# A change to a kernel

A Trainium2 kernel in raw Bass for eight cores. Each change is traced through the code before it is run; then its result is given, and at the end why.

## The inputs

From the reference program:

~~~python
kernel_name = 'mk_seq_preln_d1_jaxref_2048_5c7816'
def setup_inputs(seed: int = 0):
    np.random.seed(seed)
    _w = jnp.asarray
    def _L0_attn_setup():
        import jax, jax.numpy as jnp
        import numpy as np
        B, S, H = (2, 2048, 2048)
        NH, HD = (16, H // 16)
        WINDOW = 1024
        THETA = 10000.0
        EPS = 1e-06
        def rmsnorm(x, w):
            var = jnp.mean(jnp.square(x), axis=-1, keepdims=True)
            return x * jax.lax.rsqrt(var + EPS) * w
        def rope(x, cos, sin):
            d2 = x.shape[-1] // 2
            x1, x2 = (x[..., :d2], x[..., d2:])
            c = cos[None, :, None, :]
            s = sin[None, :, None, :]
            return jnp.concatenate([x1 * c - x2 * s, x2 * c + x1 * s], axis=-1)
        key = jax.random.key(seed)
        k1, k2, k3 = jax.random.split(key, 3)
        sc = 1.0 / np.sqrt(H)
        return {'hidden_states': jax.random.normal(k1, (B, S, H), dtype=jnp.float32), 'Wqkv': jax.random.normal(k2, (H, 3 * H), dtype=jnp.float32) * sc, 'q_norm_w': jnp.ones((H,), dtype=jnp.float32), 'k_norm_w': jnp.ones((H,), dtype=jnp.float32), 'Wo': jax.random.normal(k3, (H, H), dtype=jnp.float32) * sc}
    _L0_attn_in = _L0_attn_setup()
    def _L0_ffn_setup():
        import jax, jax.numpy as jnp
        import numpy as np
        def ternary_quantize(t, threshold, scale):
            return jnp.where(t > threshold, scale, jnp.where(t < -threshold, -scale, 0.0)).astype(t.dtype)
        key = jax.random.key(seed)
        k1, k2, k3 = jax.random.split(key, 3)
        B, S, D = (4, 4096, 2048)
        x = jax.random.normal(k1, (B, S, D), dtype=jnp.float32)
        weight = jax.random.normal(k2, (D, D), dtype=jnp.float32) * 0.02
        rram_variation = jax.random.normal(k3, (D, D), dtype=jnp.float32) * 0.05
        return {'x': x, 'weight': weight, 'rram_variation': rram_variation}
    _L0_ffn_in = _L0_ffn_setup()
    _d = {
        "L0_attn_hidden_states": _L0_attn_in["hidden_states"],
        "L0_attn_Wqkv": _L0_attn_in["Wqkv"],
        "L0_attn_q_norm_w": _L0_attn_in["q_norm_w"],
        "L0_attn_k_norm_w": _L0_attn_in["k_norm_w"],
        "L0_attn_Wo": _L0_attn_in["Wo"],
        "L0_ffn_weight": _L0_ffn_in["weight"],
        "L0_ffn_rram_variation": _L0_ffn_in["rram_variation"],
    }
    _x0 = _d["L0_attn_hidden_states"]
    _d["L0_attn_hidden_states"] = jax.random.normal(jax.random.fold_in(jax.random.key(seed), 1), (1, 8192, 2048), dtype=_x0.dtype)
    del _x0
    return _d
~~~

## The kernel

This version passes the check below. Parts that the changes do not touch are left out, as marked.

~~~python
import numpy as np
import ml_dtypes
import concourse.bass as bass
import concourse.mybir as mybir
from concourse.bass_utils import run_bass_kernel_spmd
F32 = mybir.dt.float32
BF16 = mybir.dt.bfloat16
AF = mybir.ActivationFunctionType
ALU = mybir.AluOpType
bfdt = ml_dtypes.bfloat16
NCORES = 8
S, D = 8192, 2048
NH = 16
NT = 16
NQ = 8
LN_EPS = 1e-5
RMS_EPS = 1e-6
THETA = 10000.0
NEG = -1e30
V0, Q0, K0, V1, V2, V3, END = 0, 16, 48, 112, 128, 144, 160
BLOCKS = ([(8, V0, Q0)] + [(c, Q0 + 8 * c, Q0 + 8 * (c + 1)) for c in range(4)]
          + [(4 + c, K0 + 16 * c, K0 + 16 * (c + 1)) for c in range(4)]
          + [(9, V1, V2), (10, V2, V3), (11, V3, END)])
HEADS = [12, 13, 14, 15, 0, 1, 2, 3, 4, 5, 6, 7, 8, 9, 10, 11]
POS = {h: p for p, h in enumerate(HEADS)}
VLAG = 1
NSTEP = NH * NQ
NPAIR = NSTEP // 2
NFF = 64
NFF_B = 44
NFF_K = 56
FF_LATE = {6: 56, 7: 57, 8: 58, 9: 59, 15: 60, 16: 61, 17: 62, 18: 63}
FF_AT = {}
ROPEQ_AT = {}
# ... lines 35 to 49 left out
def build_nc():
    nc = bass.Bass("TRN2", target_bir_lowering=False)
    x_d = nc.dram_tensor("x_all", [NT * 128, D], F32, kind="ExternalInput").ap()
    wqkv_d = nc.dram_tensor("wqkv", [12, 128, 8192], F32, kind="ExternalInput").ap()
    wo_d = nc.dram_tensor("wo", [4, 128, 8192], F32, kind="ExternalInput").ap()
    wfT_d = nc.dram_tensor("wfT", [4, 128, 8192], F32, kind="ExternalInput").ap()
    rrT_d = nc.dram_tensor("rrT", [4, 128, 8192], F32, kind="ExternalInput").ap()
    qkw_d = nc.dram_tensor("qkw", [128, 2 * NH], F32, kind="ExternalInput").ap()
    cos_d = nc.dram_tensor("cosT", [128, 2048], F32, kind="ExternalInput").ap()
    sin_d = nc.dram_tensor("sinT", [128, 2048], F32, kind="ExternalInput").ap()
    role_d = nc.dram_tensor("role", [1, 1], mybir.dt.int32, kind="ExternalInput").ap()
    mask_d = nc.dram_tensor("mask", [128, 1280], BF16, kind="ExternalInput").ap()
    y_d = nc.dram_tensor("y", [NQ * 128, D], F32, kind="ExternalOutput").ap()
    vhbm = nc.dram_tensor("vhbm", [3, 128, 8192], BF16, kind="Internal").ap()
    qhbm = nc.dram_tensor("qhbm", [NH, 128, 1024], BF16, kind="Internal").ap()
    ffhbm = nc.dram_tensor("ffhbm", [4, 128, 8192], BF16, kind="Internal").ap()
    ident_dram = nc.inline_tensor(np.eye(128, dtype=bfdt), name="ident_c")
    ones_dram = nc.inline_tensor(np.ones((128, 128), dtype=bfdt), name="ones_c")
    bias_np = np.tile(np.array([LN_EPS, RMS_EPS, 128.0 * RMS_EPS], dtype=np.float32)[None, :], (128, 1))
    bias_dram = nc.inline_tensor(bias_np, name="bias_c")
    def sb(name, shape, dtype):
        return nc.alloc_sbuf_tensor(name, shape, dtype).ap()
    RA = sb("RA", [128, 32768], BF16)
    RB = sb("RB", [128, 32768], BF16)
    RC = sb("RC", [128, 16384], BF16)
    RW = sb("RW", [128, 16384], BF16)
    stg = sb("stg", [128, 4096], BF16)
    sq = sb("sq", [128, 1024], F32)
    tmp = sb("tmp", [128, 1024], BF16)
    ident = sb("ident", [128, 128], BF16)
# ... lines 80 to 92 left out
    ps = nc.alloc_psum_tensor("ps", [128, 4096], F32).ap()
    psb = ps.bitcast(BF16)
# ... lines 95 to 97 left out
    RA32, RB32, RC32, RW32 = (r.bitcast(F32) for r in (RA, RB, RC, RW))
    stg32 = stg.bitcast(F32)
    def xslot(t):
        return RB32[:, 2048 * (t % 4):2048 * (t % 4 + 1)]
    def xln(t):
        return RB[:, 16384 + 2048 * (t % 2):16384 + 2048 * (t % 2 + 1)]
    def xlnT(d, tok, n):
        return RA[:, 2048 * d + tok:2048 * d + tok + n]
    def rows(region, width, off, stride, n, m):
        return bass.AP(region.tensor, off, [[width, 128], [stride, n], [1, m]])
    def bank(b):
        return ps[:, 512 * b:512 * (b + 1)]
    def bankb(b, n):
        return psb[:, 1024 * b:1024 * b + n]
    def vbank(g):
        return bank({END - 6: 5, END - 5: 6, END - 4: 5, END - 3: 6, END - 2: 7, END - 1: 7}.get(g, g % 3))
    def wslot(b):
        return RW[:, 8192 * (b % 2):8192 * (b % 2 + 1)]
    def kT(h, tok, n):
        return RB[:, 2048 * h + tok:2048 * h + tok + n]
    def qT(p, tok, n):
        return RC[:, 1024 * p + tok:1024 * p + tok + n]
    def vstg(n):
        return stg[:, 512 * (n % 4):512 * (n % 4 + 1)]
    QACC = [3, 4]
    KACC = [6, 7, 3, 4]
    ONESB = [5, 5, 5, 6, 7, 3]
# ... lines 125 to 128 left out
    k_hl = ([tmp[:, 512 * i:512 * (i + 1)] for i in range(2)] + [sq.bitcast(BF16)[:, 1024 + 512 * i:1536 + 512 * i] for i in range(2)]
# ... lines 130 to 133 left out
    def sqs(n):
        return sq[:, 512 * (n % 2):512 * (n % 2 + 1)]
    def fw(k):
        if k < NFF_B // 2:
            return RB32[:, 12288 + 1024 * (k % 2):12288 + 1024 * (k % 2 + 1)]
        return RC32[:, 4096 + 1024 * (k % 2):4096 + 1024 * (k % 2 + 1)]
    def fr(k):
        if k < NFF_B // 2:
            return RB32[:, 14336 + 1024 * (k % 2):14336 + 1024 * (k % 2 + 1)]
        return RC32[:, 6144 + 1024 * (k % 2):6144 + 1024 * (k % 2 + 1)]
    def fo(u):
        if u >= NFF_K:
            return stg[:, 2048 + 512 * (u % 4):2048 + 512 * (u % 4 + 1)]
        return stg[:, 512 * (u % 8):512 * (u % 8 + 1)]
    mask_first, mask_last, mask_all = RW[:, 0:128], RW[:, 128:256], RW[:, 256:1280]
    def sm(n):
        c = 640 + 1152 * (n % 2)
        return RW32[:, c:c + 1152]
    sqb = sq.bitcast(BF16)
    def place(n, l):
        if n % 2 == 0:
            return 8 if l == 4 else l - (l > 4)
        return 0 if l == 4 else l + (l < 4)
    def prob(n):
        if n % 7 == 2:
            return stg[:, 2560:3712]
        if n % 7 == 3:
            return sqb[:, 0:1152]
        o = (5888, 7040, 0, 0, 10752, 11904, 13056)[n % 7]
        return RW[:, o:o + 1152]
    def pT_place(m):
        return (stg, 4096, 0) if m % 2 == 0 else (RW, 16384, 8192)
    def pT_even(m):
        r, w, o = pT_place(m)
        return rows(r, w, o, 256, 8, 128)
    def pT_odd_words(m):
        r, w, o = pT_place(m)
        return rows(stg32 if w == 4096 else RW32, w // 2, (o + 384) // 2, 128, 8, 64)
    def pT_ninth_words(m):
        r, w, o = pT_place(m)
        return rows(stg32 if w == 4096 else RW32, w // 2, (o + 2048) // 2, 192, 2, 64)
    def pT_in(m, u):
        r, w, o = pT_place(m)
        c0, c1 = (0, 128) if u == 0 else (128, 256) if u == 9 else (0, 256)
        return r[:, o + 256 * u + c0:o + 256 * u + c1]
    VBASE = [0, 8192, 24576]
    def vtile(h, t):
        c, o = h // 4, 128 * (h % 4)
        if c == 3:
            return RC[:, 8192 + 512 * t + o:8192 + 512 * t + o + 128]
        return RA[:, VBASE[c] + 512 * t + o:VBASE[c] + 512 * t + o + 128]
    def scores(n):
        return ps[:, 0:1152] if n % 2 == 0 else ps[:, 1408:2560]
    WOB = [24576, 0, 8192, 16384]
    def x2(j, c0, n):
        return RA32[:, 2048 * j + c0:2048 * j + c0 + n]
    def xq(j):
        return stg[:, 2048 * (j % 2):2048 * (j % 2 + 1)]
    def ffw(c, d):
        if c < 2:
            return RW[:, 8192 * c + 512 * d:8192 * c + 512 * (d + 1)]
        return RB[:, 8192 * (c - 2) + 512 * d:8192 * (c - 2) + 512 * (d + 1)]
    def sem(name):
        return nc.alloc_semaphore(name)
# ... lines 198 to 202 left out
    pj_mm, pj_free = sem("pj_mm"), sem("pj_free")
    v0_spill = [sem(f"v0_spill{i}") for i in range(4)]
    v_spill = [sem(f"v_spill{i}") for i in range(4)]
# ... lines 206 to 218 left out
    q_back = [sem(f"q_back{i}") for i in range(2)]
    v_back = [sem(f"v_back{i}") for i in range(3)]
    s_mm, s_max, p_exp, p_rcp, p_out = (sem(n) for n in ("s_mm", "s_max", "p_exp", "p_rcp", "p_out"))
    even_pe, odd_pe, ninth_pe, even_out, odd_out, ninth_out, pv_mm, o_out = (
        sem(n) for n in ("even_pe", "odd_pe", "ninth_pe", "even_out", "odd_out", "ninth_out", "pv_mm", "o_out"))
    wo_in = [sem(f"wo_in{i}") for i in range(4)]
    xr_in = [sem(f"xr_in{i}") for i in range(8)]
    ff_back = [sem(f"ff_back{i}") for i in range(4)]
    wo_mm, x2_out, l2_bn, l2_aggr, l2_std, l2_thr, l2_gt, xq_out = (
        sem(n) for n in ("wo_mm", "x2_out", "l2_bn", "l2_aggr", "l2_std", "l2_thr", "l2_gt", "xq_out"))
# ... lines 229 to 231 left out
    with nc.Block() as block:
        @block.sync
        def _(e):
            e.dma_start(out=bias[:], in_=bias_dram.ap()).then_inc(c_in[0], 16)
            e.dma_start(out=role[:], in_=role_d).then_inc(c_in[4], 16)
            e.dma_start(out=xslot(0), in_=x_d[0:128, :]).then_inc(x_in[0], 16)
            e.dma_start(out=ident[:], in_=ident_dram.ap()).then_inc(c_in[1], 16)
            e.dma_start(out=xslot(1), in_=x_d[128:256, :]).then_inc(x_in[1], 16)
            e.dma_start(out=ones[:], in_=ones_dram.ap()).then_inc(c_in[2], 16)
            e.wait_ge(w_in[0][2], 16)
# ... lines 242 to 247 left out
            def ff_load(k):
                c, i = divmod(k, 8)
                if k >= 2:
                    e.wait_ge(ff_out, 2 * k - 2)
                e.dma_start(out=fw(k), in_=wfT_d[c][:, 1024 * i:1024 * (i + 1)]).then_inc(fw_in[k % 2], 16)
                e.dma_start(out=fr(k), in_=rrT_d[c][:, 1024 * i:1024 * (i + 1)]).then_inc(fr_in[k % 2], 16)
# ... lines 254 to 257 left out
            for g in range(Q0, V1):
# ... lines 259 to 261 left out
                for u in FF_AT.get(g, []):
# ... lines 263 to 266 left out
                    if u % 4 == 3:
                        q = u // 4
                        e.wait_ge(ff_out, u + 1)
                        e.dma_start(out=ffhbm[q // 4][:, 2048 * (q % 4):2048 * (q % 4 + 1)],
                                    in_=stg[:, 2048 * (q % 2):2048 * (q % 2 + 1)]).then_inc(ff_spill[q % 2], 16)
                if g in ROPEQ_AT:
                    p = ROPEQ_AT[g]
                    if p >= 4:
                        e.wait_ge(q_rope, p + 1)
                        e.dma_start(out=qhbm[p], in_=qT(p, 0, 1024)).then_inc(q_spill[p // 8], 16)
            e.wait_ge(ff_out, NFF_K)
            for g in range(V1, V3):
                c, t = 1 + (g - V1) // 16, g % 16
                if g < V1 + 4:
                    s = slice(512 * t, 512 * (t + 1))
                    e.dma_start(out=k_rawc[:, s], in_=cos_d[:, s]).then_inc(ktab_in[t], 16)
                    e.dma_start(out=k_raws[:, s], in_=sin_d[:, s]).then_inc(ktab_in[t], 16)
                e.wait_ge(pj_free, g + 1)
                e.dma_start(out=vhbm[c][:, 512 * t:512 * (t + 1)], in_=vstg(g)).then_inc(v_spill[g % 4], 16)
            e.wait_ge(pj_mm, V3)
            e.dma_start(out=RW[:, 0:1280], in_=mask_d).then_inc(mask_in, 16)
            e.wait_ge(k_rope, 32)
            e.dma_start(out=rows(RC, 16384, 4096, 1024, 4, 1024),
                        in_=bass.AP(qhbm.tensor, 4 * 131072, [[1024, 128], [131072, 4], [1, 1024]])).then_inc(q_back[0], 16)
            e.wait_ge(pj_mm, END)
            for i in range(4):
                e.wait_ge(v0_spill[i], 16 * 4)
                e.wait_ge(v_spill[i], 16 * 8)
            for c, n in ((0, 4), (1, 18)):
                e.wait_ge(pv_mm, n)
                e.dma_start(out=RA[:, VBASE[c]:VBASE[c] + 8192], in_=vhbm[c]).then_inc(v_back[c], 16)
            e.wait_ge(pv_mm, 32)
            e.dma_start(out=rows(RC, 16384, 8192, 1024, 8, 1024),
                        in_=bass.AP(qhbm.tensor, 8 * 131072, [[1024, 128], [131072, 8], [1, 1024]])).then_inc(q_back[1], 16)
            e.wait_ge(pv_mm, 48)
            e.dma_start(out=RA[:, VBASE[2]:VBASE[2] + 8192], in_=vhbm[2]).then_inc(v_back[2], 16)
            for j in (4, 5):
                e.dma_start(out=x2(j, 0, 2048), in_=x_d[1024 + 128 * j:1152 + 128 * j, :]).then_inc(xr_in[j], 16)
            for c, j0 in ((0, 0), (1, 2), (2, 6)):
                e.wait_ge(pv_mm, 64 + 32 * c)
                for j in (j0, j0 + 1):
                    e.dma_start(out=x2(j, 0, 2048), in_=x_d[1024 + 128 * j:1152 + 128 * j, :]).then_inc(xr_in[j], 16)
            for i in range(2):
                e.wait_ge(ff_spill[i], 16 * 7)
                e.wait_ge(ffl_spill[i], 16)
            e.dma_start(out=RW[:, 0:8192], in_=ffhbm[0]).then_inc(ff_back[0], 16)
            e.dma_start(out=RW[:, 8192:16384], in_=ffhbm[1]).then_inc(ff_back[1], 16)
            for j in range(NQ):
                e.wait_ge(xq_out, j + 1)
                e.dma_start_transpose(out=rows(RC, 16384, 128 * j, 1024, 16, 128), in_=xq(j)).then_inc(xq_T[j % 2], 16)
            e.wait_ge(wo_mm, 32)
            e.dma_start(out=RB[:, 0:8192], in_=ffhbm[2]).then_inc(ff_back[2], 16)
            e.dma_start(out=RB[:, 8192:16384], in_=ffhbm[3]).then_inc(ff_back[3], 16)
            for n in range(32):
                c, j = divmod(n, NQ)
                e.wait_ge(y_res, n + 1)
                e.dma_start(out=y_d[128 * j:128 * (j + 1), 512 * c:512 * (c + 1)],
                            in_=sq[:, 512 * (n % 2):512 * (n % 2 + 1)]).then_inc(y_out[n % 2], 16)
            e.wait_ge(y_out[0], 16 * 16)
            e.wait_ge(y_out[1], 16 * 16)
        @block.gpsimd
        def _(e):
# ... lines 329 to 348 left out
            def ffl_load(k):
                c, i = divmod(k, 8)
                e.dma_start(out=fw(k), in_=wfT_d[c][:, 1024 * i:1024 * (i + 1)]).then_inc(fwl_in[k % 2], 16)
                e.dma_start(out=fr(k), in_=rrT_d[c][:, 1024 * i:1024 * (i + 1)]).then_inc(frl_in[k % 2], 16)
            def ffl_store(q):
                e.wait_ge(ff_out, 4 * q + 4)
                e.dma_start(out=ffhbm[q // 4][:, 2048 * (q % 4):2048 * (q % 4 + 1)],
                            in_=stg[:, 2048:4096]).then_inc(ffl_spill[q % 2], 16)
# ... lines 357 to 364 left out
            def wo_load(c, k):
                e.dma_start(out=RB[:, WOB[c] + 2048 * k:WOB[c] + 2048 * (k + 1)],
                            in_=wo_d[c][:, 2048 * k:2048 * (k + 1)]).then_inc(wo_in[c], 16)
            for n in range(NSTEP):
# ... lines 369 to 371 left out
                if n >= 36 and n % 32 in (4, 8, 12, 16):
                    c = n // 32 - 1
                    e.wait_ge(s_mm, 32 * (c + 1))
                    wo_load(c, n % 32 // 4 - 1)
                if n in (106, 114, 122):
                    k = (n - 106) // 8
                    e.wait_ge(s_mm, 8 * (13 + k))
                    wo_load(3, k)
            e.wait_ge(s_mm, NSTEP)
            wo_load(3, 3)
        @block.tensor
        def _(e):
            e.wait_ge(c_in[1], 16)
            def w_wait(b, k):
                e.wait_ge(w_in[b % 2][k], 16 * (b // 2 + 1))
            def bank_free(g):
                if g >= 3:
                    e.wait_ge(pj_free, g - 2)
            def v_group(b, g, t):
                if g < END - 6:
                    bank_free(g)
                elif g == END - 6:
                    e.wait_ge(rms_std, 6)
                elif g in (END - 4, END - 3):
                    e.wait_ge(pj_free, g - 1)
                elif g == END - 1:
                    e.wait_ge(pj_free, g)
                for d in range(16):
                    if t == 0 and d % 4 == 0:
                        w_wait(b, d // 4)
                    m = e.matmul(vbank(g), xlnT(d, 128 * t, 128), wslot(b)[:, 512 * d:512 * (d + 1)],
                                 start=(d == 0), stop=(d == 15))
                m.then_inc(pj_mm, 1)
            def qk_group(b, g, hh, tok, first):
                bank_free(g)
                for d in range(16):
                    if first and d % 4 == 0:
                        w_wait(b, d // 4)
                    m = e.matmul(bank(g % 3), wslot(b)[:, 512 * d + 128 * hh:512 * d + 128 * (hh + 1)],
                                 xlnT(d, tok, 512), start=(d == 0), stop=(d == 15))
                m.then_inc(pj_mm, 1)
            def sum_rows(n, hl):
                if n == 0:
                    e.wait_ge(c_in[2], 16)
                e.wait_ge(hl_out, 2 * (n + 1))
                if n in (1, 2):
                    e.wait_ge(rms_std, n)
                e.matmul(bank(ONESB[n]), ones[:], hl[0], start=True, stop=False)
                e.matmul(bank(ONESB[n]), ones[:], hl[1], start=False, stop=True).then_inc(ones_mm, 1)
            e.wait_ge(c_in[4], 16)
            has_halo = e.value_load(role[0:1, 0:1])
            def program(halo):
# ... lines 424 to 459 left out
                def q_ap(n):
                    p, j = divmod(n, NQ)
                    return qT(p, 128 * j, 128)
                def s_part(n, base, k0, k1):
                    p, j = divmod(n, NQ)
                    cut = min(max(NQ - j, k0), k1) if not halo else k0
                    masked = [(0, mask_first)] if k0 == 0 and cut == 0 else []
                    if k1 == 9:
                        masked.append((8, mask_last))
                    if cut > k0:
                        m = e.matmul(ps[:, base + 128 * k0:base + 128 * cut], ident[:], mask_all[:, 0:128 * (cut - k0)],
                                     start=True, stop=cut == k1)
                    if cut < k1:
                        m = e.matmul(ps[:, base + 128 * cut:base + 128 * k1], q_ap(n), kT(HEADS[p], 128 * (j + cut), 128 * (k1 - cut)),
                                     start=cut == k0, stop=not masked)
                    for i, (u, mask) in enumerate(masked):
                        m = e.matmul(ps[:, base + 128 * u:base + 128 * (u + 1)], ident[:], mask, start=False, stop=i == len(masked) - 1)
                    return m
                def s_ready(n):
                    p, j = divmod(n, NQ)
                    if j == 0:
                        e.wait_ge(k_rope, 2 * (p + 1))
                    if n == 32:
                        e.wait_ge(q_back[0], 16)
                    if n == 64:
                        e.wait_ge(q_back[1], 16)
                def s_wide(n):
                    if n % 2:
                        s_ready(n)
                    if n % 2 == 0:
                        s_part(n, 0, 0, 4)
                        s_part(n, -128, 5, 9).then_inc(s_mm, 1)
                    else:
                        s_part(n, 1536, 0, 4)
                        s_part(n, 1408, 5, 9)
                def s_last(n):
                    if n % 2 == 0:
                        s_ready(n)
                        s_part(n, 512, 4, 5)
                    else:
                        s_part(n, 896, 4, 5).then_inc(s_mm, 1)
                e.wait_ge(mask_in, 16)
                e.wait_ge(pj_free, END - 6)
                def wo_part(n, p0, p1):
                    j, c = divmod(n, 4)
                    for p in range(p0, p1):
                        h = HEADS[p]
                        m = e.matmul(bank(n % 4), qT(p, 128 * j, 128), RB[:, WOB[c] + 512 * h:WOB[c] + 512 * (h + 1)],
                                     start=(p == 0), stop=(p == NH - 1))
                    if p1 == NH:
                        m.then_inc(wo_mm, 1)
                def pv_part(m):
                    p, j = divmod(2 * m, NQ)
                    e.wait_ge(even_out, m + 1)
                    e.wait_ge(odd_out, m + 1)
                    e.wait_ge(ninth_out, m + 1)
                    if m in (16, 32, 48):
                        e.wait_ge(v_back[m // 16 - 1], 16)
                    if m % 2 == 0 and m >= 2:
                        e.wait_ge(o_out, m // 2)
                    for u in (1, 0, 9, 2, 3, 4, 5, 6, 7, 8):
                        c0, c1 = (0, 128) if u == 0 else (128, 256) if u == 9 else (0, 256)
                        o = 3584 + 256 * (m % 2)
                        mm = e.matmul(ps[:, o + c0:o + c1], vtile(HEADS[p], j + u), pT_in(m, u), start=u == 1, stop=u == 8)
                    mm.then_inc(pv_mm, 2)
                def t_tile(col, n, l):
                    b = 128 * place(n, l)
                    return e.transpose(psb[:, col:col + 128], prob(n)[:, b:b + 128], ident[:])
                def t_even(m):
                    e.wait_ge(p_out, 2 * m + 1)
                    if m == 0:
                        e.wait_ge(pj_free, END - 3)
                    else:
                        e.wait_ge(ninth_out, m)
                    for l in range(8):
                        mm = t_tile(5120 + 128 * l, 2 * m, l)
                    mm.then_inc(even_pe, 1)
                def t_ninth(m):
                    e.wait_ge(p_out, 2 * m + 2)
                    e.wait_ge(even_out, m + 1)
                    t_tile(5120, 2 * m, 8)
                    t_tile(5248, 2 * m + 1, 8).then_inc(ninth_pe, 1)
                def t_odd(m):
                    if m == 0:
                        e.wait_ge(pj_free, END - 2)
                    else:
                        e.wait_ge(odd_out, m)
                    for l in range(8):
                        mm = t_tile(6144 + 128 * l, 2 * m + 1, l)
                    mm.then_inc(odd_pe, 1)
                def attention():
                    s_last(0)
                    s_wide(0)
                    s_wide(1)
                    v_group(11, END - 4, NT - 4)
                    for k in range(NPAIR + 4):
                        i = 2 * k
                        if i < NSTEP:
                            e.wait_ge(s_max, i + 1)
                            if i + 2 < NSTEP:
                                s_last(i + 2)
                            s_last(i + 1)
                            if i + 2 < NSTEP:
                                s_wide(i + 2)
                        if k < 2:
                            v_group(11, END - 3 + 2 * k, NT - 3 + 2 * k)
                        if 0 <= k - 3 < NPAIR:
                            t_ninth(k - 3)
                            t_odd(k - 3)
                        if k >= 4:
                            if k == 4:
                                e.wait_ge(pj_free, END)
                            pv_part(k - 4)
                        if 0 <= k - 2 < NPAIR:
                            t_even(k - 2)
                        if i + 3 < NSTEP:
                            e.wait_ge(s_max, i + 2)
                            s_wide(i + 3)
                        if k == 0:
                            v_group(11, END - 2, NT - 2)
                        if NPAIR <= k < NPAIR + 3:
                            c = k - NPAIR
                            e.wait_ge(s_max, NSTEP)
                            e.wait_ge(wo_in[c], 64)
                            if c == 0:
                                e.wait_ge(o_out, 29)
                            wo_part(c, 0, NH - 1)
                attention()
                for j in range(NQ):
                    if j == 0:
                        e.wait_ge(o_out, 31)
                    if j == 4:
                        e.wait_ge(o_out, 32)
                    for c in range(4):
                        n = 4 * j + c
# ... lines 595 to 618 left out
        def _(e):
            e.wait_ge(c_in[0], 16)
            def v_evac(g):
                e.wait_ge(pj_mm, g + 1)
                if g < Q0 and g >= 4:
                    e.wait_ge(v0_spill[g % 4], 16 * (g // 4))
                if g == V1:
                    e.wait_ge(ff_spill[0], 16 * 7)
                if V1 + 4 <= g < V3:
                    e.wait_ge(v_spill[g % 4], 16 * ((g - V1) // 4))
                dst = vstg(g) if g < V3 else RC[:, 8192 + 512 * (g - V3):8192 + 512 * (g - V3 + 1)]
                e.copy(dst, vbank(g)).then_inc(pj_free, 1)
# ... lines 631 to 647 left out
            def rms_log(n, dst, scale, b):
                e.wait_ge(ones_mm, n + 1)
                e.activation(out=dst, in_=bank(ONESB[n]), func=AF.Ln, scale=scale, bias=b).then_inc(rms_ln, 1)
            def rms_root(n, dst):
                e.wait_ge(rms_ln, n + 1)
                e.activation(out=dst, in_=dst, func=AF.Exp, scale=-0.5).then_inc(rms_std, 1)
# ... lines 654 to 697 left out
            def p_part(i):
                e.wait_ge(s_max, i + 1)
                if i >= 7 and i % 2:
                    e.wait_ge(ninth_pe, (i - 7) // 2 + 1)
                elif i >= 7:
                    e.wait_ge(odd_pe, (i - 7) // 2 + 1)
                if i >= 8:
                    e.wait_ge(p_rcp, i - 7)
                e.activation(out=prob(i), in_=sm(i), func=AF.Exp, scale=-1.0, bias=negm[:, i % 8:i % 8 + 1],
                             accum_out=rowsum[:, i % 8:i % 8 + 1]).then_inc(p_exp, 1)
            e.wait_ge(ffl_spill[1], 16)
            for i in range(4):
                e.wait_ge(v_spill[i], 16 * 8)
            for k in range(NPAIR + 4):
# ... lines 712 to 715 left out
                m = k - 3
                if 0 <= m < NPAIR:
                    e.wait_ge(ninth_pe, m + 1)
                    if m >= 2:
                        e.wait_ge(pv_mm, 2 * m - 2)
                    e.copy(pT_ninth_words(m), ps[:, 2560:2688].rearrange("p (l c) -> p l c", l=2)).then_inc(ninth_out, 1)
                    e.wait_ge(odd_pe, m + 1)
                    e.copy(pT_odd_words(m), ps[:, 3072:3584].rearrange("p (l c) -> p l c", l=8)).then_inc(odd_out, 1)
# ... lines 724 to 727 left out
                if k >= 5 and k % 2:
                    qd = (k - 5) // 2
                    e.wait_ge(pv_mm, 4 * qd + 4)
                    e.copy(qT(qd // 2, 512 * (qd % 2), 512), bank(7)).then_inc(o_out, 1)
            for j in range(NQ):
# ... lines 733 to 736 left out
        def _(e):
            for t in range(NT + 1):
# ... lines 739 to 748 left out
                if t >= 1:
                    e.wait_ge(xt6_pe, t)
                    e.tensor_copy(out=rows(RA, 32768, 128 * (t - 1), 2048, 8, 128), in_=bankb(6, 1024)).then_inc(xt6_out, 1)
                if t < NT:
                    r, m = rs[:, t % 2:t % 2 + 1], mv[:, 2 * (t % 2):2 * (t % 2) + 1]
# ... lines 754 to 759 left out
            def ff_unit(u):
                k, c = u // 2, slice(512 * (u % 2), 512 * (u % 2 + 1))
                late = u >= NFF_K
                t = sq.bitcast(BF16) if late else tmp
                if late:
                    e.wait_ge(fwl_in[k % 2], 16 * ((u - NFF_K) // 4 + 1))
                else:
                    e.wait_ge(fw_in[k % 2], 16 * (k // 2 + 1))
                if u >= 1:
                    e.wait_ge(ff_out, u)
                e.tensor_single_scalar(t[:, 0:512], fw(k)[:, c], 0.2, ALU.is_gt).then_inc(ff_gt, 1)
                e.wait_ge(ff_gt, u + 1)
                e.scalar_tensor_tensor(t[:, 512:1024], fw(k)[:, c], -0.2, t[:, 0:512], ALU.is_lt, ALU.subtract).then_inc(ff_lt, 1)
                if late:
                    e.wait_ge(frl_in[k % 2], 16 * ((u - NFF_K) // 4 + 1))
                else:
                    e.wait_ge(fr_in[k % 2], 16 * (k // 2 + 1))
                e.wait_ge(ff_lt, u + 1)
                if u == 0:
                    for i in range(4):
                        e.wait_ge(v0_spill[i], 16 * 4)
                if u == NFF_K:
                    e.wait_ge(ff_spill[1], 16 * 7)
                elif u == NFF_K + 4:
                    e.wait_ge(ffl_spill[0], 16)
                elif u % 4 == 0 and u >= 8:
                    e.wait_ge(ff_spill[u // 4 % 2], 16 * (u // 8))
                e.scalar_tensor_tensor(fo(u), fr(k)[:, c], 1.0 / 0.6, t[:, 512:1024], ALU.mult, ALU.subtract).then_inc(ff_out, 1)
            def split(n, acc, hl):
                e.tensor_copy(out=hl[0], in_=bank(acc)).then_inc(hl_out, 1)
                e.wait_ge(hl_out, 2 * n + 1)
                e.tensor_sub(hl[1], bank(acc), hl[0]).then_inc(hl_out, 1)
            def tables(n, r, rawc, raws, cosr, sinr):
                e.wait_ge(rms_std, n + 1)
                e.tensor_mul(cosr, rawc, r).then_inc(tab, 1)
                e.tensor_mul(sinr, raws, r).then_inc(tab, 1)
            def rope(k, z, cosr, sinr, done):
                e.tensor_mul(tmp[64:128, :], z[0:64, :], sinr[0:64, :]).then_inc(rope_t, 1)
                e.tensor_mul(tmp[0:64, :], z[64:128, :], sinr[64:128, :]).then_inc(rope_t, 1)
                e.wait_ge(rope_t, 2 * k + 2)
                e.tensor_mul(z, z, cosr).then_inc(rope_m, 1)
                e.wait_ge(rope_m, k + 1)
                e.tensor_add(z, z, tmp[:]).then_inc(done, 1)
# ... lines 803 to 837 left out
            def k_table(n):
                c = slice(512 * n, 512 * (n + 1))
                e.wait_ge(ktab_in[n], 32)
                tables(2 + n, k_root[n], k_rawc[:, c], k_raws[:, c], k_cos[:, c], k_sin[:, c])
# ... lines 842 to 851 left out
            for k in range(32):
# ... lines 853 to 860 left out
                if k in FF_LATE:
                    ff_unit(FF_LATE[k])
            def s_part(i):
                e.wait_ge(s_mm, i + 1)
                if i >= 2:
                    e.wait_ge(p_exp, i - 1)
                e.tensor_scalar(out=sm(i), in0=scores(i), scalar1=-1.0, scalar2=None, op0=ALU.mult, op1=ALU.min,
                                accum_out=negm[:, i % 8:i % 8 + 1]).then_inc(s_max, 1)
            for i in range(4):
                e.wait_ge(v_spill[i], 16 * 8)
            for k in range(NPAIR + 3):
                if k < NPAIR:
                    s_part(2 * k)
                m = k - 3
                if m >= 0:
                    e.wait_ge(even_pe, m + 1)
                    if m >= 2:
                        e.wait_ge(pv_mm, 2 * m - 2)
                    e.tensor_copy(out=pT_even(m), in_=bankb(5, 1024).rearrange("p (l c) -> p l c", l=8)).then_inc(even_out, 1)
# ... lines 880 to 882 left out
                if 0 <= n < NSTEP:
                    e.wait_ge(p_exp, n + 2)
                    if n >= 8:
                        e.wait_ge(p_out, n - 6)
                    e.reciprocal(rinv[:, n % 8:n % 8 + 2], rowsum[:, n % 8:n % 8 + 2]).then_inc(p_rcp, 2)
            for j in range(NQ):
                b0 = 24 * (j % 2)
                e.wait_ge(xr_in[j], 16)
                for c in range(4):
                    n = 4 * j + c
                    e.wait_ge(wo_mm, n + 1)
                    e.tensor_add(x2(j, 512 * c, 512), bank(n % 4), x2(j, 512 * c, 512)).then_inc(x2_out, 1)
                    e.wait_ge(x2_out, n + 1)
                    e.bn_stats(out=bnst[:, b0 + 6 * c:b0 + 6 * (c + 1)], in_=x2(j, 512 * c, 512)).then_inc(l2_bn, 1)
                mn, va = mv[:, 2 * (j % 2):2 * (j % 2) + 1], std[:, j % 2:j % 2 + 1]
                th, tl = thr[:, 2 * (j % 2):2 * (j % 2) + 1], thr[:, 2 * (j % 2) + 1:2 * (j % 2) + 2]
# ... lines 899 to 921 left out
_NC_CACHE = {}
def kernel(L0_attn_hidden_states, L0_attn_Wqkv, L0_attn_q_norm_w, L0_attn_k_norm_w,
           L0_attn_Wo, L0_ffn_weight, L0_ffn_rram_variation):
    X = np.ascontiguousarray(np.asarray(L0_attn_hidden_states, dtype=np.float32)
                             .reshape(S, D))
    def blocks(w):
        n = w.shape[1] // 512
        return np.ascontiguousarray(w.reshape(16, 128, n, 512).transpose(2, 1, 0, 3).reshape(n, 128, 8192))
# ... lines 930 to 970 left out
~~~

## The check

Each version is built for the chip and then run in the instruction-level simulator with its race detector on. The run must end, and the outputs must be finite and agree with the reference within bounds. A version can fail by a data race, a semaphore race, a deadlock, NaN or inf, wrong values, a read of memory that it has not written, or a refusal by the build. The simulator fills memory that was never written with NaN and refuses most reads of bytes that still belong to an earlier tile.

## Change 1, to the kernel above

~~~diff
--- before.py
+++ after.py
@@ -73,9 +73,7 @@
     RB = sb("RB", [128, 32768], BF16)
     RC = sb("RC", [128, 16384], BF16)
     RW = sb("RW", [128, 16384], BF16)
-    stg = sb("stg", [128, 4096], BF16)
-    sq = sb("sq", [128, 1024], F32)
-    tmp = sb("tmp", [128, 1024], BF16)
+    ST = sb("ST", [128, 7168], BF16)
     ident = sb("ident", [128, 128], BF16)
     ones = sb("ones", [128, 128], BF16)
     qkw = sb("qkw_s", [128, 2 * NH], F32)
@@ -96,7 +94,9 @@
     nc.const_aps.register(F32, RMS_EPS, bias[:, 1:2])
     nc.const_aps.register(F32, 128.0 * RMS_EPS, bias[:, 2:3])
     RA32, RB32, RC32, RW32 = (r.bitcast(F32) for r in (RA, RB, RC, RW))
-    stg32 = stg.bitcast(F32)
+    ST32 = ST.bitcast(F32)
+    stg, sqb, tmp = ST[:, 0:4096], ST[:, 4096:6144], ST[:, 6144:7168]
+    stg32, sq = ST32[:, 0:2048], ST32[:, 2048:3072]
     def xslot(t):
         return RB32[:, 2048 * (t % 4):2048 * (t % 4 + 1)]
     def xln(t):
@@ -110,7 +110,7 @@
     def bankb(b, n):
         return psb[:, 1024 * b:1024 * b + n]
     def vbank(g):
-        return bank({END - 6: 5, END - 5: 6, END - 4: 5, END - 3: 6, END - 2: 7, END - 1: 7}.get(g, g % 3))
+        return bank(6 + g % 2 if g >= END - 6 else g % 3)
     def wslot(b):
         return RW[:, 8192 * (b % 2):8192 * (b % 2 + 1)]
     def kT(h, tok, n):
@@ -126,7 +126,7 @@
     q_root = [RB32[:, 8192 + 512 * i:8192 + 512 * (i + 1)] for i in range(2)]
     q_rawc, q_raws = RB32[:, 9216:10240], RB32[:, 10240:11264]
     q_cos, q_sin = RB[:, 22528:23552], RB[:, 23552:24576]
-    k_hl = ([tmp[:, 512 * i:512 * (i + 1)] for i in range(2)] + [sq.bitcast(BF16)[:, 1024 + 512 * i:1536 + 512 * i] for i in range(2)]
+    k_hl = ([tmp[:, 512 * i:512 * (i + 1)] for i in range(2)] + [sqb[:, 1024 + 512 * i:1536 + 512 * i] for i in range(2)]
             + [RC[:, c:c + 512] for c in (5120, 7168, 5632, 7680)])
     k_root = [sq[:, 0:512], sq[:, 512:1024], stg32[:, 1024:1536], stg32[:, 1536:2048]]
     k_rawc, k_raws = RC32[:, 4096:6144], RC32[:, 6144:8192]
@@ -149,33 +149,27 @@
     def sm(n):
         c = 640 + 1152 * (n % 2)
         return RW32[:, c:c + 1152]
-    sqb = sq.bitcast(BF16)
-    def place(n, l):
-        if n % 2 == 0:
-            return 8 if l == 4 else l - (l > 4)
-        return 0 if l == 4 else l + (l < 4)
+    def prob2(m):
+        r, o = ((ST, 0), (RW, 5888), (ST, 2304), (RW, 8192))[m % 4]
+        return r[:, o:o + 2304]
     def prob(n):
-        if n % 7 == 2:
-            return stg[:, 2560:3712]
-        if n % 7 == 3:
-            return sqb[:, 0:1152]
-        o = (5888, 7040, 0, 0, 10752, 11904, 13056)[n % 7]
-        return RW[:, o:o + 1152]
+        o = 1152 * (n % 2)
+        return prob2(n // 2)[:, o:o + 1152]
     def pT_place(m):
-        return (stg, 4096, 0) if m % 2 == 0 else (RW, 16384, 8192)
-    def pT_even(m):
+        return ((ST, 7168, 4608), (RW, 16384, 10496), (RW, 16384, 12800))[m % 3]
+    def pT_tiles(m):
         r, w, o = pT_place(m)
-        return rows(r, w, o, 256, 8, 128)
-    def pT_odd_words(m):
-        r, w, o = pT_place(m)
-        return rows(stg32 if w == 4096 else RW32, w // 2, (o + 384) // 2, 128, 8, 64)
-    def pT_ninth_words(m):
-        r, w, o = pT_place(m)
-        return rows(stg32 if w == 4096 else RW32, w // 2, (o + 2048) // 2, 192, 2, 64)
+        return rows(r, w, o, 128, 18, 128)
     def pT_in(m, u):
         r, w, o = pT_place(m)
-        c0, c1 = (0, 128) if u == 0 else (128, 256) if u == 9 else (0, 256)
-        return r[:, o + 256 * u + c0:o + 256 * u + c1]
+        if u == 0:
+            return rows(r, w, o, 128, 1, 128)
+        if u == 9:
+            return rows(r, w, o + 2176, 128, 1, 128)
+        return rows(r, w, o + 128 * u, 1024, 2, 128)
+    def o_cols(m, c0, c1):
+        o = 3072 + 512 * (m // 2 % 2) + 256 * (m % 2)
+        return ps[:, o + c0:o + c1].rearrange("p (a c) -> p a c", c=128)
     VBASE = [0, 8192, 24576]
     def vtile(h, t):
         c, o = h // 4, 128 * (h % 4)
@@ -183,7 +177,7 @@
             return RC[:, 8192 + 512 * t + o:8192 + 512 * t + o + 128]
         return RA[:, VBASE[c] + 512 * t + o:VBASE[c] + 512 * t + o + 128]
     def scores(n):
-        return ps[:, 0:1152] if n % 2 == 0 else ps[:, 1408:2560]
+        return ps[:, 1536 * (n % 2):1536 * (n % 2) + 1152]
     WOB = [24576, 0, 8192, 16384]
     def x2(j, c0, n):
         return RA32[:, 2048 * j + c0:2048 * j + c0 + n]
@@ -219,8 +213,8 @@
     q_back = [sem(f"q_back{i}") for i in range(2)]
     v_back = [sem(f"v_back{i}") for i in range(3)]
     s_mm, s_max, p_exp, p_rcp, p_out = (sem(n) for n in ("s_mm", "s_max", "p_exp", "p_rcp", "p_out"))
-    even_pe, odd_pe, ninth_pe, even_out, odd_out, ninth_out, pv_mm, o_out = (
-        sem(n) for n in ("even_pe", "odd_pe", "ninth_pe", "even_out", "odd_out", "ninth_out", "pv_mm", "o_out"))
+    t_in = [sem(f"t_in{i}") for i in range(3)]
+    pv_mm, o_out = sem("pv_mm"), sem("o_out")
     wo_in = [sem(f"wo_in{i}") for i in range(4)]
     xr_in = [sem(f"xr_in{i}") for i in range(8)]
     ff_back = [sem(f"ff_back{i}") for i in range(4)]
@@ -288,24 +282,14 @@
             e.wait_ge(k_rope, 32)
             e.dma_start(out=rows(RC, 16384, 4096, 1024, 4, 1024),
                         in_=bass.AP(qhbm.tensor, 4 * 131072, [[1024, 128], [131072, 4], [1, 1024]])).then_inc(q_back[0], 16)
-            e.wait_ge(pj_mm, END)
-            for i in range(4):
-                e.wait_ge(v0_spill[i], 16 * 4)
-                e.wait_ge(v_spill[i], 16 * 8)
-            for c, n in ((0, 4), (1, 18)):
-                e.wait_ge(pv_mm, n)
-                e.dma_start(out=RA[:, VBASE[c]:VBASE[c] + 8192], in_=vhbm[c]).then_inc(v_back[c], 16)
-            e.wait_ge(pv_mm, 32)
-            e.dma_start(out=rows(RC, 16384, 8192, 1024, 8, 1024),
-                        in_=bass.AP(qhbm.tensor, 8 * 131072, [[1024, 128], [131072, 8], [1, 1024]])).then_inc(q_back[1], 16)
-            e.wait_ge(pv_mm, 48)
-            e.dma_start(out=RA[:, VBASE[2]:VBASE[2] + 8192], in_=vhbm[2]).then_inc(v_back[2], 16)
-            for j in (4, 5):
-                e.dma_start(out=x2(j, 0, 2048), in_=x_d[1024 + 128 * j:1152 + 128 * j, :]).then_inc(xr_in[j], 16)
-            for c, j0 in ((0, 0), (1, 2), (2, 6)):
-                e.wait_ge(pv_mm, 64 + 32 * c)
-                for j in (j0, j0 + 1):
-                    e.dma_start(out=x2(j, 0, 2048), in_=x_d[1024 + 128 * j:1152 + 128 * j, :]).then_inc(xr_in[j], 16)
+            for m in range(NPAIR):
+                e.wait_ge(p_out, 2 * m + 2)
+                if m == 1:
+                    e.wait_ge(pj_mm, END)
+                if m >= 3:
+                    e.wait_ge(pv_mm, 2 * m - 4)
+                e.dma_start_transpose(out=pT_tiles(m), in_=prob2(m)).then_inc(t_in[m % 3], 16)
+            e.wait_ge(pv_mm, NSTEP)
             for i in range(2):
                 e.wait_ge(ff_spill[i], 16 * 7)
                 e.wait_ge(ffl_spill[i], 16)
@@ -392,10 +376,8 @@
                     bank_free(g)
                 elif g == END - 6:
                     e.wait_ge(rms_std, 6)
-                elif g in (END - 4, END - 3):
+                elif g >= END - 4:
                     e.wait_ge(pj_free, g - 1)
-                elif g == END - 1:
-                    e.wait_ge(pj_free, g)
                 for d in range(16):
                     if t == 0 and d % 4 == 0:
                         w_wait(b, d // 4)
@@ -483,21 +465,11 @@
                         e.wait_ge(q_back[0], 16)
                     if n == 64:
                         e.wait_ge(q_back[1], 16)
-                def s_wide(n):
-                    if n % 2:
-                        s_ready(n)
-                    if n % 2 == 0:
-                        s_part(n, 0, 0, 4)
-                        s_part(n, -128, 5, 9).then_inc(s_mm, 1)
-                    else:
-                        s_part(n, 1536, 0, 4)
-                        s_part(n, 1408, 5, 9)
-                def s_last(n):
-                    if n % 2 == 0:
-                        s_ready(n)
-                        s_part(n, 512, 4, 5)
-                    else:
-                        s_part(n, 896, 4, 5).then_inc(s_mm, 1)
+                def s_step(n):
+                    s_ready(n)
+                    for k0, k1 in ((0, 4), (4, 8), (8, 9)):
+                        m = s_part(n, 1536 * (n % 2), k0, k1)
+                    m.then_inc(s_mm, 1)
                 e.wait_ge(mask_in, 16)
                 e.wait_ge(pj_free, END - 6)
                 def wo_part(n, p0, p1):
@@ -510,71 +482,33 @@
                         m.then_inc(wo_mm, 1)
                 def pv_part(m):
                     p, j = divmod(2 * m, NQ)
-                    e.wait_ge(even_out, m + 1)
-                    e.wait_ge(odd_out, m + 1)
-                    e.wait_ge(ninth_out, m + 1)
+                    e.wait_ge(t_in[m % 3], 16 * (m // 3 + 1))
                     if m in (16, 32, 48):
                         e.wait_ge(v_back[m // 16 - 1], 16)
-                    if m % 2 == 0 and m >= 2:
-                        e.wait_ge(o_out, m // 2)
+                    if m % 2 == 0 and m >= 4:
+                        e.wait_ge(o_out, m // 2 - 1)
                     for u in (1, 0, 9, 2, 3, 4, 5, 6, 7, 8):
                         c0, c1 = (0, 128) if u == 0 else (128, 256) if u == 9 else (0, 256)
-                        o = 3584 + 256 * (m % 2)
-                        mm = e.matmul(ps[:, o + c0:o + c1], vtile(HEADS[p], j + u), pT_in(m, u), start=u == 1, stop=u == 8)
+                        mm = e.matmul(o_cols(m, c0, c1), vtile(HEADS[p], j + u), pT_in(m, u), start=u == 1, stop=u == 8)
                     mm.then_inc(pv_mm, 2)
-                def t_tile(col, n, l):
-                    b = 128 * place(n, l)
-                    return e.transpose(psb[:, col:col + 128], prob(n)[:, b:b + 128], ident[:])
-                def t_even(m):
-                    e.wait_ge(p_out, 2 * m + 1)
-                    if m == 0:
-                        e.wait_ge(pj_free, END - 3)
-                    else:
-                        e.wait_ge(ninth_out, m)
-                    for l in range(8):
-                        mm = t_tile(5120 + 128 * l, 2 * m, l)
-                    mm.then_inc(even_pe, 1)
-                def t_ninth(m):
-                    e.wait_ge(p_out, 2 * m + 2)
-                    e.wait_ge(even_out, m + 1)
-                    t_tile(5120, 2 * m, 8)
-                    t_tile(5248, 2 * m + 1, 8).then_inc(ninth_pe, 1)
-                def t_odd(m):
-                    if m == 0:
-                        e.wait_ge(pj_free, END - 2)
-                    else:
-                        e.wait_ge(odd_out, m)
-                    for l in range(8):
-                        mm = t_tile(6144 + 128 * l, 2 * m + 1, l)
-                    mm.then_inc(odd_pe, 1)
                 def attention():
-                    s_last(0)
-                    s_wide(0)
-                    s_wide(1)
+                    s_step(0)
+                    s_step(1)
                     v_group(11, END - 4, NT - 4)
                     for k in range(NPAIR + 4):
                         i = 2 * k
-                        if i < NSTEP:
+                        if i + 2 < NSTEP:
                             e.wait_ge(s_max, i + 1)
-                            if i + 2 < NSTEP:
-                                s_last(i + 2)
-                            s_last(i + 1)
-                            if i + 2 < NSTEP:
-                                s_wide(i + 2)
+                            s_step(i + 2)
                         if k < 2:
                             v_group(11, END - 3 + 2 * k, NT - 3 + 2 * k)
-                        if 0 <= k - 3 < NPAIR:
-                            t_ninth(k - 3)
-                            t_odd(k - 3)
                         if k >= 4:
                             if k == 4:
                                 e.wait_ge(pj_free, END)
                             pv_part(k - 4)
-                        if 0 <= k - 2 < NPAIR:
-                            t_even(k - 2)
                         if i + 3 < NSTEP:
                             e.wait_ge(s_max, i + 2)
-                            s_wide(i + 3)
+                            s_step(i + 3)
                         if k == 0:
                             v_group(11, END - 2, NT - 2)
                         if NPAIR <= k < NPAIR + 3:
@@ -697,30 +631,36 @@
                         rms_root(n, k_root[n - 2])
             def p_part(i):
                 e.wait_ge(s_max, i + 1)
-                if i >= 7 and i % 2:
-                    e.wait_ge(ninth_pe, (i - 7) // 2 + 1)
-                elif i >= 7:
-                    e.wait_ge(odd_pe, (i - 7) // 2 + 1)
+                if i >= 8 and i % 2 == 0:
+                    m = i // 2 - 4
+                    e.wait_ge(t_in[m % 3], 16 * (m // 3 + 1))
                 if i >= 8:
                     e.wait_ge(p_rcp, i - 7)
                 e.activation(out=prob(i), in_=sm(i), func=AF.Exp, scale=-1.0, bias=negm[:, i % 8:i % 8 + 1],
                              accum_out=rowsum[:, i % 8:i % 8 + 1]).then_inc(p_exp, 1)
+            def x_back(j):
+                e.dma_start(out=x2(j, 0, 2048), in_=x_d[1024 + 128 * j:1152 + 128 * j, :]).then_inc(xr_in[j], 16)
             e.wait_ge(ffl_spill[1], 16)
             for i in range(4):
+                e.wait_ge(v0_spill[i], 16 * 4)
                 e.wait_ge(v_spill[i], 16 * 8)
             for k in range(NPAIR + 4):
                 if k < NPAIR:
                     p_part(2 * k)
                 if k < 2:
                     v_evac(END - 4 + 2 * k)
-                m = k - 3
-                if 0 <= m < NPAIR:
-                    e.wait_ge(ninth_pe, m + 1)
-                    if m >= 2:
-                        e.wait_ge(pv_mm, 2 * m - 2)
-                    e.copy(pT_ninth_words(m), ps[:, 2560:2688].rearrange("p (l c) -> p l c", l=2)).then_inc(ninth_out, 1)
-                    e.wait_ge(odd_pe, m + 1)
-                    e.copy(pT_odd_words(m), ps[:, 3072:3584].rearrange("p (l c) -> p l c", l=8)).then_inc(odd_out, 1)
+                for c, at in ((0, 2), (1, 8), (2, 16)):
+                    if k == at:
+                        e.dma_start(out=RA[:, VBASE[c]:VBASE[c] + 8192], in_=vhbm[c]).then_inc(v_back[c], 16)
+                if k == 22:
+                    e.wait_ge(pv_mm, 32)
+                    e.dma_start(out=rows(RC, 16384, 8192, 1024, 8, 1024),
+                                in_=bass.AP(qhbm.tensor, 8 * 131072, [[1024, 128], [131072, 8], [1, 1024]])).then_inc(q_back[1], 16)
+                for j0, at, n in ((4, 26, 0), (0, 38, 64), (2, 54, 96)):
+                    if at <= k < at + 2:
+                        if n:
+                            e.wait_ge(pv_mm, n)
+                        x_back(j0 + k - at)
                 if k < NPAIR:
                     p_part(2 * k + 1)
                 if k < 2:
@@ -728,7 +668,10 @@
                 if k >= 5 and k % 2:
                     qd = (k - 5) // 2
                     e.wait_ge(pv_mm, 4 * qd + 4)
-                    e.copy(qT(qd // 2, 512 * (qd % 2), 512), bank(7)).then_inc(o_out, 1)
+                    e.copy(qT(qd // 2, 512 * (qd % 2), 512), bank(6 + qd % 2)).then_inc(o_out, 1)
+            e.wait_ge(pv_mm, NSTEP)
+            x_back(6)
+            x_back(7)
             for j in range(NQ):
                 e.wait_ge(l2_aggr, j + 1)
                 e.activation(out=std[:, j % 2:j % 2 + 1], in_=mv[:, 2 * (j % 2) + 1:2 * (j % 2) + 2], func=AF.Sqrt,
@@ -760,7 +703,7 @@
             def ff_unit(u):
                 k, c = u // 2, slice(512 * (u % 2), 512 * (u % 2 + 1))
                 late = u >= NFF_K
-                t = sq.bitcast(BF16) if late else tmp
+                t = sqb if late else tmp
                 if late:
                     e.wait_ge(fwl_in[k % 2], 16 * ((u - NFF_K) // 4 + 1))
                 else:
@@ -871,12 +814,6 @@
             for k in range(NPAIR + 3):
                 if k < NPAIR:
                     s_part(2 * k)
-                m = k - 3
-                if m >= 0:
-                    e.wait_ge(even_pe, m + 1)
-                    if m >= 2:
-                        e.wait_ge(pv_mm, 2 * m - 2)
-                    e.tensor_copy(out=pT_even(m), in_=bankb(5, 1024).rearrange("p (l c) -> p l c", l=8)).then_inc(even_out, 1)
                 if k < NPAIR:
                     s_part(2 * k + 1)
                 n = 2 * k - 2
~~~

### Trace

1. Hunks in order.
 - `stg`, `sq`, `tmp` become slices of one `ST` of 7168 bf16 columns.
 - `vbank` sends the last six V groups to banks 6 and 7.
 - `k_hl` and `ff_unit` use `sqb`.
 - `prob2`, `pT_place`, `pT_tiles`, `pT_in` and `o_cols` are new layouts; `scores` odd moves to column 1536.
 - Eight even/odd/ninth semaphores' work goes to `t_in[0..2]`.
 - Sync loses its v_back, q_back[1] and xr_in loads and gains 64 transposing DMAs.
 - PE loses its transposes and the wide/last split, and has `s_step` instead.
 - ACT loses two PSUM copies and gains the moved loads.
 - DVE loses the even copy.

2. `ST` layout. `stg` is 0–4096, `sqb` 4096–6144, `tmp` 6144–7168. `sq` is `ST32[:, 2048:3072]`, bf16 4096–6144, so it agrees with `sqb`. The total is 4096+2048+1024=7168, so no growth. `k_root` through `stg32` keeps its bytes.

3. Overlap of the attention buffers. `prob2`: ST 0–2304, RW 5888–8192, ST 2304–4608, RW 8192–10496. `pT`: ST 4608–6912, RW 10496–12800, RW 12800–15104. `sm` is RW32 640–2944, bf16 1280–5888; masks 0–1280. Nothing overlaps.

4. Do old readers of ST still run when attention writes it? ACT waits `ffl_spill[1]` and all `v_spill` before `p_part(0)`; ff unit 60 waited `ffl_spill[0]`. `k_root`, `k_hl` and late-unit data in `sq` and `tmp` are used by DVE work before `s_part(0)`, or by PE under `hl_out`/`rms_std`. `p_part` waits `s_max`. The first transpose into ST 4608–6912 follows `k_rope` 32 and `p_out` 2. Ordered.

5. RW 8192–16384 is `wslot(1)`, read by block 11 up to group END-1. `prob2(3)` is first written by `p_part(6)` at k=3; ACT passed `v_evac(END-1)` at k=1, which waits `pj_mm` END. `pT(1)` is guarded by `if m == 1: e.wait_ge(pj_mm, END)`. Closed.

6. Banks of the last V groups: 154→6, 155→7, 156→6, 157→7, 158→6, 159→7. Banks 6 and 7 earlier held `KACC` and `ONESB[3]`, `ONESB[4]`. Group 154 waits `rms_std` 6, so all six Ln reads are done, and those follow the splits through `hl_out` and `ones_mm`. Group 155 follows on the same in-order engine. Groups 156–159 wait `pj_free` g-1, meaning group g-2, the bank's previous user, is out. Is that a circular wait? Group 158 (PE, k=0) needs 156 out: ACT does that at k=0. Group 159 (k=1) needs 157 out, also ACT k=0 given the partly hidden second `v_evac` call. None of these evacuations needs a later PE item.

7. Scores. Even n uses banks 0–2, odd n banks 3–5 (1536–2688). `pj_free` END-6 covers groups 0–153, all `g % 3` users; banks 3–5 of the ones sums are covered by `rms_std` 6. Parts (0,4),(4,8),(8,9) each sit in one bank. With j=1 in the non-halo program, part (4,8) has cut 7: the mask matmul starts, then the score matmul has start False on other columns, whose bits are clear. By the Trainium skill's PSUM page these overwrite. Part (8,9) starts, then adds `mask_last`. `s_step(i+2)` waits `s_max` i+1, so the bank's reader has finished, and the two parities never share a bank.

8. Does the layout fit the transposed tiles? The transpose puts source block t at `o + 128 t`, the same form as the kernel's `xq(j)` transpose with 16 tiles. Even step tile l is at 128l; odd step tile l is at 1152+128l and has u=l+1, giving 128u+1024. `pT_in` uses stride 1024, u=9 at 2176, u=0 at 0. Correct. `o_cols` has matching [128, 2, 128] or [128, 1, 128] shapes. The removed `place` permutation is not needed, since scores are now in natural order.

9. The DMA page requires HWDGE, 2-byte data, an SBUF destination, partitions a multiple of 16 and 32-byte alignment. Issue is from sync, bf16, 128 partitions; offsets 2304, 5888, 4608, 10496 and 12800 doubled all divide by 32. Two transposing streams would corrupt each other, but the added ACT DMAs are plain copies, so only SP transposes.

10. Transposes versus their users. m=0: `p_out` 2, then `t_in[0]` 16. m=3: `pv_mm` 2, pair 0 consumed, then `t_in[0]` 32. m=63: `pv_mm` 122, pairs 0–60 consumed; `t_in[0]` 352=16·22. Two DMAs on one `t_in` never overlap, because pv(m-3) itself waited the earlier count. `prob(8)` waits `t_in[0]` 16, pair 0 already read; `prob(126)` waits pair 59, `t_in[2]` 320=16·20. The odd half follows on ACT. GpSimd's in-place scaling (its lines are left out) precedes through `p_out`.

11. PV output. m=0 goes to bank 6 after `pj_free` END. m=4 reuses bank 6 and waits `o_out` 1; m=62 in bank 7 waits `o_out` 30, which is qd=29. ACT reads `bank(6 + qd % 2)` after `pv_mm` 4qd+4. Pair m odd begins with start in the same bank as pair m-1, whose group is complete and whose data is not cleared. Good.

12. Loads moved to ACT. v_back[0] at k=2 follows `v_evac(END-1)`, so RA is free of xlnT readers; vhbm is complete through the `v0_spill` and `v_spill` waits. q_back[1] at k=22 waits `pv_mm` 32, so the RC V tiles of pairs 0–15 are consumed. Its source qhbm was awaited in the old sync order only in left-out lines; ACT comes after sync through `t_in` and PE. x2(4), x2(5) land in RA 16384–24576, which no V tile uses. x2(0,1) wait 64, x2(2,3) wait 96, x2(6,7) wait 128; these match VBASE 0, 8192, 24576.

13. Can ACT's new waits stall the loop? At k=22 it waits for pair 15, which PE issues at its k=19; that needs `s_max` 40 and `t_in` of pair 15, reached with `p_exp` 38 and DVE k=16. ACT has issued 45 exps. At k=38 and 54 the needed pairs 31 and 47 are PE trips 35 and 51. PE trip 31 needs q_back[1], issued at ACT k=22. `p_part(2k)` needs pair k-4 transposed, which needs pv of pair k-7, PE trip k-3. No cycle.

14. Tail. `wo_part` at k=64 to 66 uses banks 0–2 after `s_max` 128, and PV is in 6 and 7. Its p=14, j=0 operand is qd=28, `o_out` 29. Sync's RW reload waits `pv_mm` 128, by which time masks, `sm`, `prob2` and `pT` are all read. DVE's `xq` writes into ST follow `wo_mm`, after every transpose.

15. No printed line leaves a fault. The riskiest access is the transpose into a shared `pT` slot, closed by `e.wait_ge(pv_mm, 2 * m - 4)`. What remains is left-out uses of the renamed buffers, and builder limits on an 18-tile transpose. The forecast is a pass.

Verdict before the run: it passes the check (chance of passing: 80 in 100).

### Result

The version passed the check. It also gave the right result on a Trainium2 chip.

## Why change 1 passed

A near version failed with a data race:

~~~text
RaceCondition: Single-core race (core 0)
WRITE(RW) without proper synchronization with prior op READ(RW) which is PE instruction #2840, but this WRITE is only synchronized with PE instructions through #2815. The current op is SDMA packets on HWDGE queue of SP (qSPDynamicHW) engines 0,1,2,3,4,5,6,7,8,9,10,11,12,13,14,15 (#147 on engine 0).
Prior Instruction I-4129 :  PE Matmult out=[dt.float32@ps_set+3584:[[4096, 128], [1, 512]]] in=[dt.bfloat16@RW_set+10240:[[16384, 128], [1, 512]], dt.bfloat16@RA_set+10112:[[32768, 128], [1, 128]]] start_tensor_calc=False stop_tensor_calc=False tile_size=(128, 128) tile_position=(0, 0) 
[cut]
~~~

From that version to this one:

~~~diff
--- before.py
+++ after.py
@@ -157,5 +157,5 @@
         return prob2(n // 2)[:, o:o + 1152]
     def pT_place(m):
-        return ((RW, 16384, 10496), (RW, 16384, 12800), (ST, 7168, 4608))[m % 3]
+        return ((ST, 7168, 4608), (RW, 16384, 10496), (RW, 16384, 12800))[m % 3]
     def pT_tiles(m):
         r, w, o = pT_place(m)
@@ -285,4 +285,6 @@
             for m in range(NPAIR):
                 e.wait_ge(p_out, 2 * m + 2)
+                if m == 1:
+                    e.wait_ge(pj_mm, END)
                 if m >= 3:
                     e.wait_ge(pv_mm, 2 * m - 4)
~~~

The easiest place to break is the first transpose into each `pT` slot that lies in `RW` columns 8192 to 16384. Those columns are `wslot(1)`, the weights of block 11, which the TensorEngine still reads in `v_group` up to group `END - 1`, inside the first attention trips. The sync queue's transposes wait for `p_out`, which for pair 0 does not cover the last of those matmuls, and `pv_mm` is waited only from m=3.

The slot order keeps this right. `pT_place` gives pair 0 the `ST` slot at 4608, outside `RW`. Pair 1, the first to write `RW` (10496 to 12800), is also preceded by `if m == 1: e.wait_ge(pj_mm, END)`, though its `p_out` 4 already covers those matmuls: it follows `s_mm` 6, and PE issues `s_step(5)` after `v_group` of `END - 1`. Pair 2 and later follow on the same queue, behind that wait.

The near version put pair 0 at `RW` 10496 and had no `pj_mm` wait. Its message names an SP-queue DMA writing `RW` while a matmul reads `RW_set+10240`, 512 columns, so 10240 to 10752, into `ps_set+3584`, bank 7. The two ranges share 10496 to 10752. The write was ordered only after PE instruction #2815, and the read is #2840. The deciding rule comes from the code and the message: a DMA into those bytes must be ordered after the last matmul that reads them.

The trace in hindsight. The forecast was right. Step 5 looked at the deciding place, block 11's slot against the new `RW` users; what closed it was the `ST` slot of pair 0. Step 15 instead called the slot reuse under `pv_mm` the riskiest access; the near version kept that wait and raced on the first use.

Step 13 is false in "that needs `s_max` 40": in trip 19 `pv_part(15)` follows the wait for `s_max` 39, and the wait for `s_max` 40, before `s_step(i + 3)`, comes after it. The step asked for more than the code does, so its conclusion stands.

Step 1 is false in "Eight even/odd/ninth semaphores": the diff removes six, and `pv_mm` and `o_out` from the same list stay.

Neither slip touches the verdict. Steps 4, 6, 10 and 12 leaned on left-out lines. The pass settles the doubt about an 18-tile transpose.

To carry over. When a DMA takes over writing a region whose earlier contents another engine still reads, check the first write into each slot for a wait on that last reader, since a reuse wait that starts at a later trip does not cover it.
